# A change to a kernel

A Trainium2 kernel in raw Bass. Each change is traced through the code before it is run; then its result is given, and at the end why.

## The inputs

From the reference program:

~~~python
kernel_name = 'mk_seq_postln_d1_jaxref_r4_dfec09'
_drawn_inputs = setup_inputs
def setup_inputs(seed: int=0):
    np.random.seed(seed)
    _w = jnp.asarray
    def _L0_attn_setup():
        import jax, jax.numpy as jnp
        import numpy as np
        B, T, C = (4, 512, 256)
        NUM_HEADS = 16
        OUT_DIM = 256
        HEAD_DIM = OUT_DIM // NUM_HEADS
        key = jax.random.key(seed)
        kx, kk, kq, kv, kp = jax.random.split(key, 5)
        return {'x': jax.random.normal(kx, (B, T, C), dtype=jnp.float32), 'W_key': jax.random.normal(kk, (OUT_DIM, C), dtype=jnp.float32), 'W_query': jax.random.normal(kq, (OUT_DIM, C), dtype=jnp.float32), 'W_value': jax.random.normal(kv, (OUT_DIM, C), dtype=jnp.float32), 'W_proj': jax.random.normal(kp, (OUT_DIM, OUT_DIM), dtype=jnp.float32)}
    _L0_attn_in = _L0_attn_setup()
    def _L0_ffn_setup():
        import jax, jax.numpy as jnp
        import numpy as np
        DIM = 256
        NUM_EXPERTS = 8
        HIDDEN = 1024
        CAP_FACTOR = 2.0
        B, S = (4, 512)
        key = jax.random.key(seed)
        ks = jax.random.split(key, 6)
        scale_r = 1.0 / np.sqrt(DIM)
        scale_1 = 1.0 / np.sqrt(DIM)
        scale_2 = 1.0 / np.sqrt(HIDDEN)
        return {'x': jax.random.normal(ks[0], (B, S, DIM), dtype=jnp.float32), 'router_w': jax.random.uniform(ks[1], (NUM_EXPERTS, DIM), jnp.float32, -scale_r, scale_r), 'w1': jax.random.uniform(ks[2], (NUM_EXPERTS, DIM, HIDDEN), jnp.float32, -scale_1, scale_1), 'b1': jax.random.uniform(ks[3], (NUM_EXPERTS, HIDDEN), jnp.float32, -scale_1, scale_1), 'w2': jax.random.uniform(ks[4], (NUM_EXPERTS, HIDDEN, DIM), jnp.float32, -scale_2, scale_2), 'b2': jax.random.uniform(ks[5], (NUM_EXPERTS, DIM), jnp.float32, -scale_2, scale_2)}
    _L0_ffn_in = _L0_ffn_setup()
    _d = {'L0_attn_x': _L0_attn_in['x'], 'L0_attn_W_key': _L0_attn_in['W_key'], 'L0_attn_W_query': _L0_attn_in['W_query'], 'L0_attn_W_value': _L0_attn_in['W_value'], 'L0_attn_W_proj': _L0_attn_in['W_proj'], 'L0_ffn_router_w': _L0_ffn_in['router_w'], 'L0_ffn_w1': _L0_ffn_in['w1'], 'L0_ffn_b1': _L0_ffn_in['b1'], 'L0_ffn_w2': _L0_ffn_in['w2'], 'L0_ffn_b2': _L0_ffn_in['b2']}
    _x0 = _d['L0_attn_x']
    _d['L0_attn_x'] = jax.random.normal(jax.random.fold_in(jax.random.key(seed), 1), (8, 512, 256), dtype=_x0.dtype)
    del _x0
    return _d
def setup_inputs(seed=0):
    import zlib
    import numpy as np
    out = dict(_drawn_inputs(seed))
    spreads = {}
    factors = {'L0_ffn_b1': 8.0, 'L0_ffn_b2': 8.0}
    for name, (base, spread) in spreads.items():
        noise = np.random.default_rng([zlib.crc32(name.encode()), seed]).standard_normal(out[name].shape)
        drawn = base * np.exp(spread * noise) if base else spread * noise
        out[name] = jnp.asarray(drawn.astype(out[name].dtype))
    for name, factor in factors.items():
        out[name] = (out[name] * factor).astype(out[name].dtype)
    return out
~~~

## The kernel

This version passes the check below. Parts that the changes do not touch are left out, as marked.

~~~python
import numpy as np
import concourse.bass as bass
from concourse import mybir
from contextlib import ExitStack
F32 = mybir.dt.float32
F32R = mybir.dt.float32r
BF16 = mybir.dt.bfloat16
I32 = mybir.dt.int32
U32 = mybir.dt.uint32
ALU = mybir.AluOpType
ACT = mybir.ActivationFunctionType
AX = mybir.AxisListType
P = 128
B, T, C = 8, 512, 256
H, D = 16, 16
E, HID = 8, 1024
CAP = int(T * 2.0 / E) + 1
KC = C // P
TT = T // P
KH = HID // P
PAIRS = H // 2
GROUPS = H // 4
VW = 32
BIG_NEG = -1.0e30
EPS = 1e-5
S_SCALE = float(C) ** -1 * float(D) ** -0.5
O_SCALE = float(C) ** -0.5 * float(C) ** -0.5
K_PARTS = (0, 0, 1, 1, 0, 2)
Q_PARTS = (0, 1, 0, 1, 2, 0)
BLOCKS = len(K_PARTS) + len(Q_PARTS)
KQ = len(K_PARTS) * D
KM = KQ + 3
ST_UNITS = (((0, 0, 0),), ((0, 1, 0), (0, 3, 384)), ((0, 2, 0), (1, 2, 256)), ((1, 0, 0),), ((1, 1, 0), (1, 3, 384)))
UP = len(ST_UNITS)
ST_AT = {(h, kb): (u, c) for u, unit in enumerate(ST_UNITS) for h, kb, c in unit}
N_UNITS = [(qb, h - heads + 1, heads) for h in range(H) for qb, heads in ((3, 1), (2, 1), (1, 2), (0, 4)) if (h + 1) % heads == 0]
NU = len(N_UNITS)
N_QUARTER = NU // 4
ST_RING, N_RING, PT_RING = 2, 3, 4
STAGES = (
# ... lines 41 to 74 left out
)
NAT_LEAD = 3
HH = H // 2
EARLY = 6
ROUNDS = -(-CAP // 8)
CUTS_AT = ((B, 1), (B, 12))
ROUND_AT = [(B - 1, place) for place in (1, 2, 8, 11, 12, 16, 17, 23, 25, 26, 32, 38, 39)]
ROUND_AT += [(B, place) for place in (1, 5, 12, 16)]
STARTED = [(-2, stage, n) for stage in ("qk", "v", "stack") for n in range(4)]
STARTED += [(-1, "stack", 0), (-1, "nmcut", 0), (-1, "nm", 0)]
AV_PLACES = (4, 5, 6, 7)
BY_ACT = ("qk", "v", "nm", "ot")
BY_DVE = ("onorm", "proj", "pick", "picked")
def steps():
    for i in range(-3, B + 1):
        for g in range(4):
            nat_b, nat_0 = (4 * i + g + NAT_LEAD) // 4, (4 * i + g + NAT_LEAD) % 4 * N_QUARTER
            for k in range(10):
                if (i, g, k) == (-1, 3, 0):
                    yield "nmcut", 0, 0
                    yield "nm", 0, 0
                if 0 <= i < B:
                    yield "st", i, (2 * g) * UP + k
                if 0 <= nat_b < B:
                    for n in range(N_QUARTER * k // 10, N_QUARTER * (k + 1) // 10):
                        yield "nat", nat_b, nat_0 + n
                group = i * GROUPS + g - 1
                if k in AV_PLACES and 0 <= group < B * GROUPS:
                    yield "av", group, AV_PLACES.index(k)
                if (i, g, k) == (-2, 0, 0):
                    for stage, n in (("qk", 0), ("qk", 1), ("stack", 0), ("centre", 0), ("qk", 2), ("qk", 3), ("v", 0), ("v", 1), ("v", 2), ("v", 3)):
                        yield stage, 0, n
                if (i, g, k) == (-1, 2, 0):
                    yield "fold", 0, 0
                for gg, kk, stage, ahead, n in STAGES:
                    if (gg, kk) == (g, k) and 0 <= i + ahead < B and (i, stage, n) not in STARTED:
                        yield stage, i + ahead, n
                        if (i, stage, n) == (-1, "qk", 1):
                            yield "stack", 1, 0
                place = 10 * g + k
                if (i, place) == (B - 1, 1):
                    yield "pick", 0, 0
                if (i, place) in ROUND_AT:
                    yield "round", 0, ROUND_AT.index((i, place))
                if (i, place) in CUTS_AT:
                    yield "cut", 0, CUTS_AT.index((i, place))
                if (i, place) == (B, 17):
                    yield "picked", 0, 0
                    yield "fetch", 0, 0
def numbers(stages):
    return {x: n for n, x in enumerate(x for x in steps() if x[0] in stages)}
def pick_round(nc, link, pool, best, at, r):
    src, eight = pool[r % 2], slice(8 * r, 8 * r + 8)
    link(nc.vector.max(best[:, eight], src[:, :]))
    link(nc.vector.max_index(at[:, eight], best[:, eight], src[:, :]))
    if r + 1 < ROUNDS:
        link(nc.vector.match_replace(pool[(r + 1) % 2][:, :], best[:, eight], src[:, :], -1.0))
def weight_parts(ahead, name, slot):
    m, n = (KC, HID) if name == "w1" else (KH, C)
    both = ahead[name][:, slot, :].bitcast(F32R).rearrange("p (i m n) -> p i m n", i=2, m=m)
    return both[:, 0, :, :], both[:, 1, :, :]
def attention(nc, ctx, xt_d, x_d, wqkv_d, wp_d, wpn_d, rw_d, x1_d, acc_d, ident, scores, chosen, w1_d, w2_d, ahead):
    def sb(name, shape, dt):
        return ctx.enter_context(nc.sbuf_tensor(name, shape, dt))
    def pb(name, shape, dt=F32):
        return ctx.enter_context(nc.psum_tensor(name, shape, dt))
    def sem(name):
        return ctx.enter_context(nc.semaphore(name))
# ... lines 143 to 173 left out
    half = sb("half", [P, TT], F32)
# ... lines 175 to 184 left out
    av_ps = pb("av_ps", [P, T])
    stage_ps = [pb(f"stage_ps{n}", [P, T]) for n in range(2)]
    early = EARLY * E
    row_pool = [sb(f"row_pool{n}", [early, T], F32) for n in range(2)]
    best = sb("best", [early, 8 * ROUNDS], F32)
    best_at = sb("best_at", [early, 8 * ROUNDS], U32)
    best_f = sb("best_f", [early, 8 * ROUNDS], F32)
    base_i = sb("base_i", [P, EARLY], I32)
    w_in = sem("w_in")
    wp_in = sem("wp_in")
# ... lines 195 to 203 left out
    dve_step = sem("dve_step")
# ... lines 205 to 223 left out
    dve_ready = sem("dve_ready")
    dve_free = sem("dve_free")
# ... lines 226 to 231 left out
    scored = sem("scored")
    best_ready = sem("best_ready")
    left_in = sem("left_in")
    bases = sem("bases")
    part_d = nc.dram_tensor("part_d", [2, 2, 3, 2, P, T], BF16).ap()
    act_no, dve_no = numbers(BY_ACT), numbers(BY_DVE)
    banked = [x for x in steps() if x[0] in BY_ACT + BY_DVE]
    turn_no = {x: n for n, x in enumerate(banked)}
    def is_first(stage, b):
        return stage in ("qk", "v") and b == 0
    def stage_bank(stage, b, n):
        return st_ps[act_no[(stage, b, n)] % ST_RING] if is_first(stage, b) else stage_ps[turn_no[(stage, b, n)] % 2]
    block = ctx.enter_context(nc.Block())
    @block.sync
    def _(sp):
        def load_xt(b):
            sp.dma_start(xt[:, :, :], xt_d[:, b * T:(b + 1) * T].rearrange("(k p) n -> p k n", p=P)).then_inc(xt_in, 16)
# ... lines 249 to 251 left out
        for stage, b, n in steps():
# ... lines 253 to 270 left out
            elif stage == "stack":
# ... lines 272 to 275 left out
                for which, stack, blocks in ((0, qst, Q_PARTS), (1, kst, K_PARTS)):
                    for at, part in enumerate(blocks):
                        src = part_d[which, b % 2, part, n, :, :].rearrange("(h d) n -> d h n", d=D)
                        sp.dma_start(stack[at * D:(at + 1) * D, b % 2, HH * n:HH * (n + 1), :], src).then_inc(stack_in[n][b % 2], 16)
                if (b, n) == (B - 1, 1):
                    sp.wait_ge(x_split, B)
                    sp.wait_ge(qk_rest, 4 * B)
                    sp.dma_start(ahead["w1_raw"][:, :, :], w1_d[0].rearrange("(k p) n -> p k n", p=P)).then_inc(ahead["w1_in"], 16)
                    sp.dma_start(ahead["w2_raw"][:, :, :], w2_d[0].rearrange("(k p) n -> p k n", p=P)).then_inc(ahead["w2_in"], 16)
            elif stage == "picked":
                sp.wait_ge(best_ready, 1)
                sp.dma_start(chosen["left_f"][0:EARLY, :], best_f[:, P:P + 1]).then_inc(left_in, 16)
                sp.dma_start(chosen["left_gate"][0:EARLY, :], best[:, P:P + 1]).then_inc(left_in, 16)
            elif stage == "x1" and n == TT - 1:
                sp.wait_ge(x1_ready, TT * (b + 1))
                for dst in (x1_d, acc_d):
                    sp.dma_start(dst[b * T:(b + 1) * T, :].rearrange("(t p) n -> p t n", p=P), res[:, b % 2, :, :]).then_inc(x1_out, 16)
        sp.wait_ge(x1_out, 32 * B)
        sp.wait_ge(left_in, 32)
        sp.wait_ge(ahead["w1_in"], 16)
        sp.wait_ge(ahead["w2_in"], 16)
    @block.gpsimd
    def _(pool):
        made = [0]
        def link(ins):
            made[0] += 1
            ins.then_inc(pool_step, 1)
            pool.wait_ge(pool_step, made[0])
        link(nc.gpsimd.memset(ident[:, :], 0.0))
        link(nc.gpsimd.affine_select(out=ident[:, :], in_=ident[:, :], compare_op=ALU.not_equal, fill=1.0, base=0,
                                     pattern=[[-1, P]], channel_multiplier=1))
        nc.gpsimd.tensor_copy(ident_b[:, :], ident[:, :]).then_inc(consts, 1)
        nc.gpsimd.memset(mean_of[:, :], 1.0 / C).then_inc(rw_mean, 1)
        link(nc.gpsimd.memset(tri[:, :, :], 0.0))
        nc.gpsimd.affine_select(out=tri[:, 3, :], in_=tri[:, 3, :], compare_op=ALU.is_ge, fill=BIG_NEG, base=0,
                                pattern=[[-1, P]], channel_multiplier=1).then_inc(consts, 1)
        link(nc.gpsimd.memset(half[:, :], -0.5))
        link(nc.gpsimd.memset(zero[:, :], 0.0))
        nc.gpsimd.iota(base_i[:, :], pattern=[[T, EARLY]], base=0, channel_multiplier=0).then_inc(bases, 1)
        for stage, b, n in steps():
            if stage == "st":
                pool.wait_ge(exp_done, (b * PAIRS * UP) + n + 1)
# ... lines 318 to 321 left out
                nc.gpsimd.affine_select(out=x, in_=x, compare_op=ALU.is_ge, fill=0.0, base=0,
                                        pattern=[[0, len(tiles)], [1, P]], channel_multiplier=-1).then_inc(masked, 1)
            elif stage == "qk" and b:
                tile = 4 * b + n
# ... lines 326 to 366 left out
        for stage, b, n in steps():
# ... lines 368 to 429 left out
    def _(dve):
        made = [0]
        def link(ins):
            made[0] += 1
            ins.then_inc(dve_step, 1)
            dve.wait_ge(dve_step, made[0])
# ... lines 436 to 439 left out
        for stage, b, n in steps():
# ... lines 441 to 493 left out
            elif stage == "proj":
# ... lines 495 to 503 left out
                if n == TT - 1:
# ... lines 505 to 508 left out
                    made[0] += TT
                    dve.wait_ge(dve_step, made[0])
                    nc.vector.tensor_scalar_add(ve[:, :], mv[:, :, 1], EPS).then_inc(var_ready, 1)
            elif stage == "logit":
                u = scores[:, :, b, :]
                dve.wait_ge(dve_free, dve_no[("proj", b, TT - 1)] + 1)
                dve.wait_ge(rstd_ready, b + 1)
                link(nc.vector.tensor_reduce(out=lmax[:, :], in_=u, axis=AX.X, op=ALU.max))
                if b >= 1:
                    dve.wait_ge(lexp, b)
                link(nc.vector.tensor_tensor(lg[:, :, :], u, lmax[:, :].unsqueeze(2).to_broadcast([P, TT, E]), ALU.subtract))
                nc.vector.tensor_tensor(lg[:, :, :], lg[:, :, :], rstd[:, :].unsqueeze(2).to_broadcast([P, TT, E]), ALU.mult).then_inc(lg_ready, 1)
            elif stage == "pick":
                nc.vector.tensor_copy(row_pool[0][:, :], ps[0:early, :]).then_inc(dve_free, 1)
                dve.wait_ge(dve_free, dve_no[(stage, b, n)] + 1)
            elif stage == "round":
                pick_round(nc, link, row_pool, best, best_at, n)
                if n == ROUNDS - 1:
                    nc.vector.tensor_copy(best_f[:, :], best_at[:, :]).then_inc(best_ready, 1)
            elif stage == "picked":
                dve.wait_ge(bases, 1)
                src = ps[:, 0:2 * early].rearrange("p (a b e) -> p a b e", a=2, b=EARLY)
                link(nc.vector.tensor_tensor(chosen["tok_no"][:, 0:EARLY, :], src[:, 0, :, :],
                                             base_i[:, :].unsqueeze(2).to_broadcast([P, EARLY, E]), ALU.add))
                nc.vector.tensor_copy(chosen["gate"][:, 0:EARLY, :], src[:, 1, :, :]).then_inc(dve_free, 1)
            elif stage == "score":
                dve.wait_ge(lexp, b + 1)
                link(nc.vector.tensor_reduce(out=lsum[:, :], in_=lge[:, :, :], axis=AX.X, op=ALU.add))
                link(nc.vector.reciprocal(linv[:, :], lsum[:, :]))
                nc.vector.tensor_tensor(scores[:, :, b, :], lge[:, :, :], linv[:, :].unsqueeze(2).to_broadcast([P, TT, E]), ALU.mult).then_inc(scored, 1)
    @block.tensor
    def _(pe):
        pe.wait_ge(w_split, 1)
        for stage, b, n in steps():
# ... lines 543 to 647 left out
            elif stage == "proj":
# ... lines 649 to 653 left out
                for k in range(KC):
                    ins = nc.tensor.matmul(ps[:, 0:C + E], o_t[:, k, toks], wp[:, k, :], start=k == 0, stop=k == KC - 1)
                ins.then_inc(dve_ready, 1)
            elif stage == "pick":
                pe.wait_ge(scored, EARLY)
                for t in range(TT):
                    ins = nc.tensor.transpose(ps[0:early, t * P:(t + 1) * P],
                                              scores[:, t, 0:EARLY, :].rearrange("p b e -> p (b e)"), ident[:, :])
                ins.then_inc(dve_ready, 1)
            elif stage == "picked":
                pe.wait_ge(best_ready, 1)
                nc.tensor.transpose(ps[:, 0:early], best_f[:, 0:P], ident[0:early, 0:early])
                nc.tensor.transpose(ps[:, early:2 * early], best[:, 0:P], ident[0:early, 0:early]).then_inc(dve_ready, 1)
LEFT = B
CHUNKS = ((0, 1, 2), (3, 4, 5), (6, 7, LEFT))
NC = len(CHUNKS)
LATE = B - EARLY
JOBS = [(0, 0), (0, 1), (1, 0), (1, 1), (0, 2), (1, 2)] + [(e, c) for e in range(2, E - 1) for c in range(NC)]
JOBS += [(E - 1, c) for c in (2, 0, 1)]
NQ = len(JOBS)
H_RING, Y_RING, TOK_RING, G_RING = 3, 2, 3, 3
TURN_AT, FETCH_AT = 6, 5
SECOND_AT = ((0, 3), (0, 4))
PIECES = 4
LO_BY_POOL = 2
PICKED_AT = (2, 3)
ROUNDS_IN = (5, 6, 6)
DOWN_AT = (2, 5, 8)
def rows_of(tile):
    return B if tile == LEFT else P
def job(q):
    e, c = JOBS[q]
    return e, CHUNKS[c], sum(rows_of(j) for j in CHUNKS[c])
FIRST_JOB = {e: min(q for q in range(NQ) if JOBS[q][0] == e) for e in range(E)}
LAST_JOB = {e: max(q for q in range(NQ) if JOBS[q][0] == e) for e in range(E)}
FINISH = [((NQ - 2, 0), "load", 6), ((NQ - 2, 1), "load", 7), ((NQ - 2, 4), "norm", 6), ((NQ - 2, 7), "norm", 7),
# ... lines 690 to 692 left out
FIN_NO = {b: n for n, b in enumerate(b for _, stage, b in FINISH if stage == "load")}
FIN_OWN = 4
def low_at(stage, e, piece):
    q, m = cut_at("cut1" if stage == "low1" else "cut2", e)
    m += (2 if stage == "low1" else 3 if e > 1 else 5) + piece
    return q + m // (KH + 2), m % (KH + 2)
# ... lines 699 to 708 left out
def expert_steps():
    rounds = 0
    yield "turn", 0, 0
    yield "rows", 0, 0
    for q in range(-1, NQ):
        for m in range(KH + 2):
            if q + 1 < NQ and m < KH:
                yield "up", q + 1, m
            for e in range(1, E):
                for stage in ("cut1", "cut2"):
                    if (q, m) == cut_at(stage, e):
                        yield stage, e, 0
            if q + 1 < len(ROUNDS_IN) and (m + 1) * ROUNDS_IN[q + 1] // (KH + 1) > m * ROUNDS_IN[q + 1] // (KH + 1):
                yield "round", 0, rounds
                rounds += 1
            for at, stage, b in FINISH:
                if (q, m) == at:
                    yield stage, b, 0
            if (q, m) == PICKED_AT:
                yield "picked", 0, 0
            if m == (1 if q < 0 else TURN_AT) and q + 2 < NQ:
                yield "turn", q + 2, 0
            if m == FETCH_AT and TOK_RING <= q + 3 < NQ:
                yield "fetch", q + 3, 0
            if q >= 0 and m in DOWN_AT:
                yield "down", q, m // 3
            for e in range(1, E):
                for stage in ("low1", "low2"):
                    for piece in range(PIECES):
                        if (q, m) == low_at(stage, e, piece):
                            yield stage, e, piece
def adds_before():
    out = {}
    for q, (e, c) in enumerate(JOBS):
        for j in CHUNKS[c]:
            out[q, j] = {}
            for x in range(B + 1) if j == LEFT else (j, LEFT):
                adders = [JOBS[qq][0] for qq in range(q) if x in CHUNKS[JOBS[qq][1]]]
                out[q, j][x] = max([n + 1 for n, adder in enumerate(adders) if adder != e], default=0)
    return out
ADDS = adds_before()
def experts(nc, ctx, x1_d, acc_d, w1_d, b1_d, w2_d, b2_d, out_d, ident, scores, chosen, ahead):
    def sb(name, shape, dt):
        return ctx.enter_context(nc.sbuf_tensor(name, shape, dt))
    def sem(name):
        return ctx.enter_context(nc.semaphore(name))
    late = LATE * E
    tok_no, gate, left_f, left_gate = (chosen[n] for n in ("tok_no", "gate", "left_f", "left_gate"))
    row_pool = [sb(f"late_pool{n}", [late, T], F32) for n in range(2)]
    best = sb("late_best", [late, 8 * ROUNDS], F32)
    best_at = sb("late_best_at", [late, 8 * ROUNDS], U32)
    best_f = sb("late_best_f", [late, 8 * ROUNDS], F32)
    base_i = sb("late_base_i", [P, LATE, E], I32)
    lbase_i = sb("lbase_i", [B, E], I32)
    left_no = sb("left_no", [B, E], U32)
# ... lines 764 to 786 left out
    h_ps = [ctx.enter_context(nc.psum_tensor(f"h_ps{n}", [P, T], F32)) for n in range(H_RING)]
    y_ps = [ctx.enter_context(nc.psum_tensor(f"y_ps{n}", [P, T], F32)) for n in range(Y_RING)]
    tp_ps = [ctx.enter_context(nc.psum_tensor(f"tp_ps{n}", [P, T], F32)) for n in range(KC)]
    pick_ps = ctx.enter_context(nc.psum_tensor("pick_ps", [P, T], F32))
    rows_ready = sem("rows_ready")
    rows_taken = sem("rows_taken")
    dve_step2 = sem("dve_step2")
    bases = sem("bases2")
    best_ready = sem("best_ready2")
    best_t = sem("best_t")
    left_in = sem("left_in2")
    picked = sem("picked")
    bias_in = sem("bias_in")
    w1_in, w2_in = ahead["w1_in"], ahead["w2_in"]
    w1_top, w2_top = ahead["w1_top"], ahead["w2_top"]
# ... lines 802 to 819 left out
    def _(sp):
        def load_w1(e):
            sp.wait_ge(w1_cut, PIECES * e)
            sp.dma_start(w1_raw[:, :, :], w1_d[e].rearrange("(k p) n -> p k n", p=P)).then_inc(w1_in, 16)
        def load_w2(e):
            sp.wait_ge(w2_cut, PIECES * e)
            sp.dma_start(w2_raw[:, :, :], w2_d[e].rearrange("(k p) n -> p k n", p=P)).then_inc(w2_in, 16)
        sp.dma_start(b1[:, :, :], b1_d.rearrange("p (e m) -> p e m", e=E)).then_inc(bias_in, 16)
        sp.dma_start(b2[:, :, :], b2_d.rearrange("e c -> (e c)").rearrange("(o n) -> o n", o=1).to_broadcast([P, E * C])).then_inc(bias_in, 16)
        load_w1(1)
        load_w2(1)
        for stage, q, n in expert_steps():
            if stage == "low1" and n == PIECES - 1 and q + 1 < E:
                load_w1(q + 1)
            elif stage == "low2" and n == PIECES - 1 and q + 1 < E:
                load_w2(q + 1)
            elif stage == "load":
                at = FIN_NO[q]
                sp.wait_ge(added[q], 16 * E)
                sp.wait_ge(added[LEFT], 16 * E)
                if at >= FIN_OWN:
                    sp.wait_ge(w1_cut, PIECES * E)
                    sp.wait_ge(w2_cut, PIECES * E)
                sp.dma_start(fin[at], acc_d[q * T:(q + 1) * T, :].rearrange("(t p) n -> p t n", p=P)).then_inc(fin_in[at], 16)
            elif stage == "picked":
                sp.wait_ge(best_ready, 1)
                sp.dma_start(left_f[EARLY:B, :], best_f[:, P:P + 1]).then_inc(left_in, 16)
                sp.dma_start(left_gate[EARLY:B, :], best[:, P:P + 1]).then_inc(left_in, 16)
        sp.wait_ge(fin_out, 16 * B)
    @block.gpsimd
    def _(pool):
        def choice(e, j):
            return left_no[:, e:e + 1] if j == LEFT else tok_no[:, j, e:e + 1]
        def gather(q):
            e, tiles, _ = job(q)
            if q >= TOK_RING:
                pool.wait_ge(tp_done, KC * (q - TOK_RING + 1))
            if LEFT in tiles:
                pool.wait_ge(picked, 2)
            for at, j in enumerate(tiles):
                nc.gpsimd.indirect_dma_start(tok[q % TOK_RING][0:rows_of(j), at, :], None, x1_d[:, :],
                                             bass.IndirectOffsetOnAxis(ap=choice(e, j), axis=0)).then_inc(tok_in[q % TOK_RING], 16)
        nc.gpsimd.iota(base_i[:, :, :], pattern=[[T, LATE], [0, E]], base=EARLY * T, channel_multiplier=0).then_inc(bases, 1)
        nc.gpsimd.iota(lbase_i[:, :], pattern=[[0, E]], base=0, channel_multiplier=T).then_inc(bases, 1)
        nc.gpsimd.memset(half2[:, :], -0.5).then_inc(bases, 1)
        gather(2)
        for stage, q, n in expert_steps():
# ... lines 867 to 894 left out
        for stage, q, n in expert_steps():
# ... lines 896 to 924 left out
        def store(b, at):
            act.wait_ge(fin_done, TT * (at + 1))
            act.dma_start(out_d[b * T:(b + 1) * T, :].rearrange("(t p) n -> p t n", p=P), fin[at]).then_inc(fin_out, 16)
        for b, at in FIN_NO.items():
# ... lines 929 to 937 left out
    def _(dve):
        made = [0]
        def link(ins):
            made[0] += 1
            ins.then_inc(dve_step2, 1)
            dve.wait_ge(dve_step2, made[0])
        for stage, q, n in expert_steps():
            if stage == "turn":
                _, _, cols = job(q)
                for k in range(KC):
                    dve.wait_ge(tp_hi, KC * q + k + 1)
                    nc.vector.tensor_tensor(tt_lo[:, q % TOK_RING, k, 0:cols], tp_ps[k][:, 0:cols],
                                            tt_hi[:, q % TOK_RING, k, 0:cols].bitcast(F32), ALU.subtract).then_inc(tp_lo, 1)
            elif stage == "round":
                if n == 0:
                    dve.wait_ge(rows_ready, 1)
                    nc.vector.tensor_copy(row_pool[0][:, :], pick_ps[0:late, :]).then_inc(rows_taken, 1)
                    dve.wait_ge(rows_taken, 1)
                pick_round(nc, link, row_pool, best, best_at, n)
                if n == ROUNDS - 1:
                    nc.vector.tensor_copy(best_f[:, :], best_at[:, :]).then_inc(best_ready, 1)
            elif stage == "picked":
                dve.wait_ge(best_t, 1)
                dve.wait_ge(bases, 3)
                src = pick_ps[:, 0:2 * late].rearrange("p (a b e) -> p a b e", a=2, b=LATE)
                link(nc.vector.tensor_copy(gate[:, EARLY:B, :], src[:, 1, :, :]))
                nc.vector.tensor_tensor(tok_no[:, EARLY:B, :], src[:, 0, :, :], base_i[:, :, :], ALU.add).then_inc(picked, 1)
                dve.wait_ge(left_in, 32)
                nc.vector.tensor_tensor(left_no[:, :], left_f[:, :], lbase_i[:, :], ALU.add).then_inc(picked, 1)
            elif stage in ("low1", "low2"):
                name, raw, hi, lo, top, done = (("w1", w1_raw, w1_hi, w1_lo, w1_top, w1_cut) if stage == "low1" else
                                                ("w2", w2_raw, w2_hi, w2_lo, w2_top, w2_cut))
                dve.wait_ge(top, q + 1)
                nc.vector.tensor_tensor(piece_of(lo[q % 2], name, n), piece_of(raw, name, n),
                                        piece_of(hi[q % 2], name, n).bitcast(F32), ALU.subtract).then_inc(done, 1)
            elif stage == "up" and q >= LO_BY_POOL:
                _, _, cols = job(q)
# ... lines 975 to 1007 left out
    def _(pe):
        for stage, q, n in expert_steps():
# ... lines 1010 to 1018 left out
                                                  ident[0:rows, 0:rows])
                    ins.then_inc(tp_done, 1)
            elif stage == "rows":
                for t in range(TT):
                    ins = nc.tensor.transpose(pick_ps[0:late, t * P:(t + 1) * P], scores[:, t, EARLY:B, :].rearrange("p b e -> p (b e)"),
                                              ident[:, :])
                ins.then_inc(rows_ready, 1)
            elif stage == "picked":
                pe.wait_ge(best_ready, 1)
                nc.tensor.transpose(pick_ps[:, 0:late], best_f[:, 0:P], ident[0:late, 0:late])
                nc.tensor.transpose(pick_ps[:, late:2 * late], best[:, 0:P], ident[0:late, 0:late]).then_inc(best_t, 1)
            elif stage == "up":
                at = KH * q + n
                if n == 0:
# ... lines 1033 to 1057 left out
def build(nc, xt_d, x_d, wqkv_d, wp_d, wpn_d, rw_d, w1_d, b1_d, w2_d, b2_d, out_d):
    x1_d = nc.dram_tensor("x1", [B * T, C], F32).ap()
    acc_d = nc.dram_tensor("acc", [B * T, C], F32).ap()
    with ExitStack() as both:
        def sb(name, shape, dt):
            return both.enter_context(nc.sbuf_tensor(name, shape, dt))
        ident = sb("ident", [P, P], F32)
        scores = sb("scores", [P, TT, B, E], F32)
        chosen = {
            "tok_no": sb("tok_no", [P, B, E], U32),
            "gate": sb("gate", [P, B, E], F32),
            "left_f": sb("left_f", [B, E], F32),
            "left_gate": sb("left_gate", [B, E], F32),
        }
        ahead = {
# ... lines 1073 to 1078 left out
            "w1_top": both.enter_context(nc.semaphore("w1_top")),
            "w2_top": both.enter_context(nc.semaphore("w2_top")),
            "w1_cut": both.enter_context(nc.semaphore("w1_cut")),
            "w2_cut": both.enter_context(nc.semaphore("w2_cut")),
            "w1_in": both.enter_context(nc.semaphore("w1_in")),
            "w2_in": both.enter_context(nc.semaphore("w2_in")),
            "tok_in0": both.enter_context(nc.semaphore("tok_in0")),
            "tok_in1": both.enter_context(nc.semaphore("tok_in1")),
        }
        with ExitStack() as ctx:
            attention(nc, ctx, xt_d, x_d, wqkv_d, wp_d, wpn_d, rw_d, x1_d, acc_d, ident, scores, chosen, w1_d, w2_d, ahead)
        with ExitStack() as ctx:
            experts(nc, ctx, x1_d, acc_d, w1_d, b1_d, w2_d, b2_d, out_d, ident, scores, chosen, ahead)
def kernel(L0_attn_x, L0_attn_W_key, L0_attn_W_query, L0_attn_W_value, L0_attn_W_proj,
           L0_ffn_router_w, L0_ffn_w1, L0_ffn_b1, L0_ffn_w2, L0_ffn_b2):
    import concourse.bacc as bacc
    from concourse.bass_utils import run_bass_kernel_spmd
    x = np.asarray(L0_attn_x).reshape(B * T, C)
    wqkv = np.concatenate([np.asarray(L0_attn_W_query).T, np.asarray(L0_attn_W_key).T, np.asarray(L0_attn_W_value).T], axis=1)
    arrays = {
        "in_xt": x.T,
        "in_x": x,
        "in_wqkv": wqkv,
        "in_wp": np.asarray(L0_attn_W_proj).T,
        "in_wpn": np.asarray(L0_attn_W_proj),
        "in_rw": np.asarray(L0_ffn_router_w).T,
        "in_w1": np.asarray(L0_ffn_w1),
        "in_b1": np.asarray(L0_ffn_b1).reshape(E, KH, P).transpose(2, 0, 1).reshape(P, E * KH),
        "in_w2": np.asarray(L0_ffn_w2),
        "in_b2": np.asarray(L0_ffn_b2),
    }
    arrays = {n: np.ascontiguousarray(a) for n, a in arrays.items()}
    nc = bacc.Bacc("TRN2", target_bir_lowering=False, num_devices=1)
    args = [nc.dram_tensor(n, a.shape, mybir.dt.from_np(a.dtype), kind="ExternalInput").ap() for n, a in arrays.items()]
    out = nc.dram_tensor("out_0", (B * T, C), F32, kind="ExternalOutput").ap()
    build(nc, *args, out)
    r = run_bass_kernel_spmd(nc, [arrays], core_ids=[0])
    return r.results[0]["out_0"].reshape(B, T, C)
~~~

## The check

Each version is built for the chip and then run in the instruction-level simulator with its race detector on. The run must end, and the outputs must be finite and agree with the reference within bounds. A version can fail by a data race, a semaphore race, a deadlock, NaN or inf, wrong values, a read of memory that it has not written, or a refusal by the build. The simulator fills memory that was never written with NaN and refuses most reads of bytes that still belong to an earlier tile.

## Change 1, to the kernel above

~~~diff
--- before.py
+++ after.py
@@ -75,11 +75,14 @@
 )
 NAT_LEAD = 3
 HH = H // 2
+HALF = T // 2
+B_AT = 64
 EARLY = 6
 ROUNDS = -(-CAP // 8)
-CUTS_AT = ((B, 1), (B, 12))
-ROUND_AT = [(B - 1, place) for place in (1, 2, 8, 11, 12, 16, 17, 23, 25, 26, 32, 38, 39)]
-ROUND_AT += [(B, place) for place in (1, 5, 12, 16)]
+CUTS_AT = ((B, 4), (B, 12))
+PICK_AT = ((B - 2, 33), (B - 2, 35), (B, 3))
+ROUND_AT = [(B - 2, place) for place in (37, 39)]
+ROUND_AT += [(B - 1, place) for place in (2, 8, 11, 12, 14, 16, 18, 20, 23, 25, 27, 29, 31, 34, 37)]
 STARTED = [(-2, stage, n) for stage in ("qk", "v", "stack") for n in range(4)]
 STARTED += [(-1, "stack", 0), (-1, "nmcut", 0), (-1, "nm", 0)]
 AV_PLACES = (4, 5, 6, 7)
@@ -112,14 +115,17 @@
                         if (i, stage, n) == (-1, "qk", 1):
                             yield "stack", 1, 0
                 place = 10 * g + k
-                if (i, place) == (B - 1, 1):
+                if (i, place) == PICK_AT[0]:
+                    yield "halved", 0, 0
+                if (i, place) == PICK_AT[1]:
                     yield "pick", 0, 0
                 if (i, place) in ROUND_AT:
                     yield "round", 0, ROUND_AT.index((i, place))
                 if (i, place) in CUTS_AT:
                     yield "cut", 0, CUTS_AT.index((i, place))
-                if (i, place) == (B, 17):
+                if (i, place) == PICK_AT[2]:
                     yield "picked", 0, 0
+                    yield "joined", 0, 0
                     yield "fetch", 0, 0
 def numbers(stages):
     return {x: n for n, x in enumerate(x for x in steps() if x[0] in stages)}
@@ -129,11 +135,26 @@
     link(nc.vector.max_index(at[:, eight], best[:, eight], src[:, :]))
     if r + 1 < ROUNDS:
         link(nc.vector.match_replace(pool[(r + 1) % 2][:, :], best[:, eight], src[:, :], -1.0))
+def take_halves(nc, halves, scores, seqs):
+    n = (seqs.stop - seqs.start) * E
+    for half in range(2):
+        yield nc.vector.tensor_copy(halves[:, :, half * B_AT:half * B_AT + n],
+                                    scores[:, 2 * half:2 * half + 2, seqs, :].rearrange("p t b e -> p t (b e)"))
+def put_halves(nc, ps, halves, n, ident):
+    for t in range(2):
+        ins = nc.tensor.transpose(ps[0:B_AT + n, t * P:(t + 1) * P], halves[:, t, 0:B_AT + n], ident[:, :])
+    return ins
+def turn_halves(nc, ps, best_f, best, n, ident):
+    rows = B_AT + n
+    for row, first, last, at in ((P, 0, 1, 0), (1, P, 0, 4 * n + B_AT)):
+        for x, begin, col in ((best_f, first, 0), (best, first, n), (best, last, 3 * n), (best_f, last, 2 * n)):
+            ins = nc.tensor.transpose(ps[0:row, at + col:at + col + rows], x[:, begin:begin + row], ident[0:rows, 0:rows])
+    return ins
 def weight_parts(ahead, name, slot):
     m, n = (KC, HID) if name == "w1" else (KH, C)
     both = ahead[name][:, slot, :].bitcast(F32R).rearrange("p (i m n) -> p i m n", i=2, m=m)
     return both[:, 0, :, :], both[:, 1, :, :]
-def attention(nc, ctx, xt_d, x_d, wqkv_d, wp_d, wpn_d, rw_d, x1_d, acc_d, ident, scores, chosen, w1_d, w2_d, ahead):
+def attention(nc, ctx, xt_d, x_d, wqkv_d, wp_d, wpn_d, rw_d, x1_d, acc_d, ident, mirror, halves, scores, chosen, w1_d, w2_d, ahead):
     def sb(name, shape, dt):
         return ctx.enter_context(nc.sbuf_tensor(name, shape, dt))
     def pb(name, shape, dt=F32):
@@ -185,10 +206,18 @@
     av_ps = pb("av_ps", [P, T])
     stage_ps = [pb(f"stage_ps{n}", [P, T]) for n in range(2)]
     early = EARLY * E
-    row_pool = [sb(f"row_pool{n}", [early, T], F32) for n in range(2)]
-    best = sb("best", [early, 8 * ROUNDS], F32)
-    best_at = sb("best_at", [early, 8 * ROUNDS], U32)
-    best_f = sb("best_f", [early, 8 * ROUNDS], F32)
+    both_halves = B_AT + early
+    row_pool = [sb(f"row_pool{n}", [both_halves, HALF], F32) for n in range(2)]
+    best = sb("best", [both_halves, 8 * ROUNDS], F32)
+    best_at = sb("best_at", [both_halves, 8 * ROUNDS], U32)
+    best_f = sb("best_f", [both_halves, 8 * ROUNDS], F32)
+    sides = sb("sides", [P, 4 * early + B_AT], F32)
+    ends = sb("ends", [1, 4 * early + B_AT], F32)
+    first_side = sb("first_side", [P, early], F32)
+    no = sb("no", [P, early], F32)
+    end_gate = sb("end_gate", [1, early], F32)
+    end_side = sb("end_side", [1, early], F32)
+    end_no = sb("end_no", [1, early], F32)
     base_i = sb("base_i", [P, EARLY], I32)
     w_in = sem("w_in")
     wp_in = sem("wp_in")
@@ -232,6 +261,10 @@
     scored = sem("scored")
     best_ready = sem("best_ready")
     left_in = sem("left_in")
+    left_out = sem("left_out")
+    halved = sem("halved")
+    sides_in = sem("sides_in")
+    mirrored = sem("mirrored")
     bases = sem("bases")
     part_d = nc.dram_tensor("part_d", [2, 2, 3, 2, P, T], BF16).ap()
     act_no, dve_no = numbers(BY_ACT), numbers(BY_DVE)
@@ -283,9 +316,9 @@
                     sp.dma_start(ahead["w1_raw"][:, :, :], w1_d[0].rearrange("(k p) n -> p k n", p=P)).then_inc(ahead["w1_in"], 16)
                     sp.dma_start(ahead["w2_raw"][:, :, :], w2_d[0].rearrange("(k p) n -> p k n", p=P)).then_inc(ahead["w2_in"], 16)
             elif stage == "picked":
-                sp.wait_ge(best_ready, 1)
-                sp.dma_start(chosen["left_f"][0:EARLY, :], best_f[:, P:P + 1]).then_inc(left_in, 16)
-                sp.dma_start(chosen["left_gate"][0:EARLY, :], best[:, P:P + 1]).then_inc(left_in, 16)
+                sp.wait_ge(left_out, 2)
+                sp.dma_start(chosen["left_f"][0:EARLY, :], end_no[:, :]).then_inc(left_in, 16)
+                sp.dma_start(chosen["left_gate"][0:EARLY, :], end_gate[:, :]).then_inc(left_in, 16)
             elif stage == "x1" and n == TT - 1:
                 sp.wait_ge(x1_ready, TT * (b + 1))
                 for dst in (x1_d, acc_d):
@@ -311,7 +344,11 @@
                                 pattern=[[-1, P]], channel_multiplier=1).then_inc(consts, 1)
         link(nc.gpsimd.memset(half[:, :], -0.5))
         link(nc.gpsimd.memset(zero[:, :], 0.0))
-        nc.gpsimd.iota(base_i[:, :], pattern=[[T, EARLY]], base=0, channel_multiplier=0).then_inc(bases, 1)
+        nc.gpsimd.iota(base_i[:, :], pattern=[[T, EARLY]], base=HALF, channel_multiplier=0).then_inc(bases, 1)
+        nc.gpsimd.memset(halves[:, :, :], 0.0).then_inc(bases, 1)
+        link(nc.gpsimd.memset(mirror[:, :], 0.0))
+        nc.gpsimd.affine_select(out=mirror[:, :], in_=mirror[:, :], compare_op=ALU.not_equal, fill=1.0, base=1 - P,
+                                pattern=[[1, P]], channel_multiplier=1).then_inc(bases, 1)
         for stage, b, n in steps():
             if stage == "st":
                 pool.wait_ge(exp_done, (b * PAIRS * UP) + n + 1)
@@ -518,19 +555,44 @@
                     dve.wait_ge(lexp, b)
                 link(nc.vector.tensor_tensor(lg[:, :, :], u, lmax[:, :].unsqueeze(2).to_broadcast([P, TT, E]), ALU.subtract))
                 nc.vector.tensor_tensor(lg[:, :, :], lg[:, :, :], rstd[:, :].unsqueeze(2).to_broadcast([P, TT, E]), ALU.mult).then_inc(lg_ready, 1)
+            elif stage == "halved":
+                dve.wait_ge(bases, 3)
+                dve.wait_ge(scored, EARLY)
+                for ins in take_halves(nc, halves, scores, slice(0, EARLY)):
+                    ins.then_inc(halved, 1)
             elif stage == "pick":
-                nc.vector.tensor_copy(row_pool[0][:, :], ps[0:early, :]).then_inc(dve_free, 1)
+                nc.vector.tensor_copy(row_pool[0][:, :], ps[0:both_halves, 0:HALF]).then_inc(dve_free, 1)
                 dve.wait_ge(dve_free, dve_no[(stage, b, n)] + 1)
             elif stage == "round":
                 pick_round(nc, link, row_pool, best, best_at, n)
                 if n == ROUNDS - 1:
                     nc.vector.tensor_copy(best_f[:, :], best_at[:, :]).then_inc(best_ready, 1)
             elif stage == "picked":
-                dve.wait_ge(bases, 1)
-                src = ps[:, 0:2 * early].rearrange("p (a b e) -> p a b e", a=2, b=EARLY)
-                link(nc.vector.tensor_tensor(chosen["tok_no"][:, 0:EARLY, :], src[:, 0, :, :],
-                                             base_i[:, :].unsqueeze(2).to_broadcast([P, EARLY, E]), ALU.add))
-                nc.vector.tensor_copy(chosen["gate"][:, 0:EARLY, :], src[:, 1, :, :]).then_inc(dve_free, 1)
+                nc.vector.tensor_copy(sides[:, :], ps[:, 0:4 * early + B_AT]).then_inc(sides_in, 1)
+                nc.vector.tensor_copy(ends[:, :], ps[0:1, 4 * early + B_AT:8 * early + 2 * B_AT]).then_inc(sides_in, 1)
+            elif stage == "joined":
+                ps = stage_bank("picked", b, n)
+                second = [ps[:, at * early:(at + 1) * early] for at in range(2)]
+                gate = chosen["gate"][:, 0:EARLY, :].rearrange("p b e -> p (b e)")
+                dve.wait_ge(sides_in, 2)
+                dve.wait_ge(mirrored, 1)
+                nc.vector.tensor_tensor(first_side[:, :], sides[:, early:2 * early], second[1], ALU.is_ge).then_inc(dve_step, 1)
+                nc.vector.tensor_tensor(gate, sides[:, early:2 * early], second[1], ALU.max).then_inc(dve_step, 1)
+                nc.vector.scalar_tensor_tensor(no[:, :], sides[:, 0:early], -float(HALF), second[0], ALU.add, ALU.subtract).then_inc(dve_step, 1)
+                made[0] += 3
+                dve.wait_ge(dve_step, made[0])
+                link(nc.vector.tensor_tensor(no[:, :], no[:, :], first_side[:, :], ALU.mult))
+                link(nc.vector.tensor_tensor(no[:, :], no[:, :], second[0], ALU.add))
+                nc.vector.tensor_tensor(chosen["tok_no"][:, 0:EARLY, :], no[:, :].rearrange("p (b e) -> p b e", b=EARLY),
+                                        base_i[:, :].unsqueeze(2).to_broadcast([P, EARLY, E]), ALU.add).then_inc(dve_free, 1)
+                a_no, a_by, b_no, b_by = (ends[:, at:at + early] for at in (0, early, 2 * early + B_AT, 3 * early + B_AT))
+                nc.vector.tensor_tensor(end_side[:, :], a_by, b_by, ALU.is_ge).then_inc(dve_step, 1)
+                nc.vector.tensor_tensor(end_gate[:, :], a_by, b_by, ALU.max).then_inc(left_out, 1)
+                nc.vector.scalar_tensor_tensor(end_no[:, :], a_no, -float(HALF), b_no, ALU.add, ALU.subtract).then_inc(dve_step, 1)
+                made[0] += 2
+                dve.wait_ge(dve_step, made[0])
+                link(nc.vector.tensor_tensor(end_no[:, :], end_no[:, :], end_side[:, :], ALU.mult))
+                nc.vector.scalar_tensor_tensor(end_no[:, :], end_no[:, :], float(HALF), b_no, ALU.add, ALU.add).then_inc(left_out, 1)
             elif stage == "score":
                 dve.wait_ge(lexp, b + 1)
                 link(nc.vector.tensor_reduce(out=lsum[:, :], in_=lge[:, :, :], axis=AX.X, op=ALU.add))
@@ -656,14 +718,16 @@
                 ins.then_inc(dve_ready, 1)
             elif stage == "pick":
                 pe.wait_ge(scored, EARLY)
-                for t in range(TT):
-                    ins = nc.tensor.transpose(ps[0:early, t * P:(t + 1) * P],
-                                              scores[:, t, 0:EARLY, :].rearrange("p b e -> p (b e)"), ident[:, :])
-                ins.then_inc(dve_ready, 1)
+                pe.wait_ge(halved, 2)
+                put_halves(nc, ps, halves, early, ident).then_inc(dve_ready, 1)
             elif stage == "picked":
                 pe.wait_ge(best_ready, 1)
-                nc.tensor.transpose(ps[:, 0:early], best_f[:, 0:P], ident[0:early, 0:early])
-                nc.tensor.transpose(ps[:, early:2 * early], best[:, 0:P], ident[0:early, 0:early]).then_inc(dve_ready, 1)
+                turn_halves(nc, ps, best_f, best, early, ident).then_inc(dve_ready, 1)
+            elif stage == "joined":
+                pe.wait_ge(sides_in, 2)
+                pe.wait_ge(bases, 3)
+                nc.tensor.matmul(stage_bank("picked", b, n)[:, 0:2 * early], mirror[:, :], sides[:, 2 * early + B_AT:],
+                                 start=True, stop=True).then_inc(mirrored, 1)
 LEFT = B
 CHUNKS = ((0, 1, 2), (3, 4, 5), (6, 7, LEFT))
 NC = len(CHUNKS)
@@ -676,7 +740,7 @@
 SECOND_AT = ((0, 3), (0, 4))
 PIECES = 4
 LO_BY_POOL = 2
-PICKED_AT = (2, 3)
+PICKED_AT, JOINED_AT = (2, 3), (2, 4)
 ROUNDS_IN = (5, 6, 6)
 DOWN_AT = (2, 5, 8)
 def rows_of(tile):
@@ -726,6 +790,8 @@
                     yield stage, b, 0
             if (q, m) == PICKED_AT:
                 yield "picked", 0, 0
+            if (q, m) == JOINED_AT:
+                yield "joined", 0, 0
             if m == (1 if q < 0 else TURN_AT) and q + 2 < NQ:
                 yield "turn", q + 2, 0
             if m == FETCH_AT and TOK_RING <= q + 3 < NQ:
@@ -747,17 +813,25 @@
                 out[q, j][x] = max([n + 1 for n, adder in enumerate(adders) if adder != e], default=0)
     return out
 ADDS = adds_before()
-def experts(nc, ctx, x1_d, acc_d, w1_d, b1_d, w2_d, b2_d, out_d, ident, scores, chosen, ahead):
+def experts(nc, ctx, x1_d, acc_d, w1_d, b1_d, w2_d, b2_d, out_d, ident, mirror, halves, scores, chosen, ahead):
     def sb(name, shape, dt):
         return ctx.enter_context(nc.sbuf_tensor(name, shape, dt))
     def sem(name):
         return ctx.enter_context(nc.semaphore(name))
     late = LATE * E
     tok_no, gate, left_f, left_gate = (chosen[n] for n in ("tok_no", "gate", "left_f", "left_gate"))
-    row_pool = [sb(f"late_pool{n}", [late, T], F32) for n in range(2)]
-    best = sb("late_best", [late, 8 * ROUNDS], F32)
-    best_at = sb("late_best_at", [late, 8 * ROUNDS], U32)
-    best_f = sb("late_best_f", [late, 8 * ROUNDS], F32)
+    both_halves = B_AT + late
+    row_pool = [sb(f"late_pool{n}", [both_halves, HALF], F32) for n in range(2)]
+    best = sb("late_best", [both_halves, 8 * ROUNDS], F32)
+    best_at = sb("late_best_at", [both_halves, 8 * ROUNDS], U32)
+    best_f = sb("late_best_f", [both_halves, 8 * ROUNDS], F32)
+    sides = sb("late_sides", [P, 4 * late + B_AT], F32)
+    ends = sb("late_ends", [1, 4 * late + B_AT], F32)
+    first_side = sb("late_first_side", [P, late], F32)
+    no = sb("late_no", [P, late], F32)
+    end_gate = sb("late_end_gate", [1, late], F32)
+    end_side = sb("late_end_side", [1, late], F32)
+    end_no = sb("late_end_no", [1, late], F32)
     base_i = sb("late_base_i", [P, LATE, E], I32)
     lbase_i = sb("lbase_i", [B, E], I32)
     left_no = sb("left_no", [B, E], U32)
@@ -795,6 +869,10 @@
     best_ready = sem("best_ready2")
     best_t = sem("best_t")
     left_in = sem("left_in2")
+    left_out = sem("left_out2")
+    halved = sem("halved2")
+    sides_in = sem("sides_in2")
+    mirrored = sem("mirrored2")
     picked = sem("picked")
     bias_in = sem("bias_in")
     w1_in, w2_in = ahead["w1_in"], ahead["w2_in"]
@@ -841,10 +919,10 @@
                     sp.wait_ge(w1_cut, PIECES * E)
                     sp.wait_ge(w2_cut, PIECES * E)
                 sp.dma_start(fin[at], acc_d[q * T:(q + 1) * T, :].rearrange("(t p) n -> p t n", p=P)).then_inc(fin_in[at], 16)
-            elif stage == "picked":
-                sp.wait_ge(best_ready, 1)
-                sp.dma_start(left_f[EARLY:B, :], best_f[:, P:P + 1]).then_inc(left_in, 16)
-                sp.dma_start(left_gate[EARLY:B, :], best[:, P:P + 1]).then_inc(left_in, 16)
+            elif stage == "joined":
+                sp.wait_ge(left_out, 2)
+                sp.dma_start(left_f[EARLY:B, :], end_no[:, :]).then_inc(left_in, 16)
+                sp.dma_start(left_gate[EARLY:B, :], end_gate[:, :]).then_inc(left_in, 16)
         sp.wait_ge(fin_out, 16 * B)
     @block.gpsimd
     def _(pool):
@@ -859,7 +937,7 @@
             for at, j in enumerate(tiles):
                 nc.gpsimd.indirect_dma_start(tok[q % TOK_RING][0:rows_of(j), at, :], None, x1_d[:, :],
                                              bass.IndirectOffsetOnAxis(ap=choice(e, j), axis=0)).then_inc(tok_in[q % TOK_RING], 16)
-        nc.gpsimd.iota(base_i[:, :, :], pattern=[[T, LATE], [0, E]], base=EARLY * T, channel_multiplier=0).then_inc(bases, 1)
+        nc.gpsimd.iota(base_i[:, :, :], pattern=[[T, LATE], [0, E]], base=EARLY * T + HALF, channel_multiplier=0).then_inc(bases, 1)
         nc.gpsimd.iota(lbase_i[:, :], pattern=[[0, E]], base=0, channel_multiplier=T).then_inc(bases, 1)
         nc.gpsimd.memset(half2[:, :], -0.5).then_inc(bases, 1)
         gather(2)
@@ -941,6 +1019,8 @@
             made[0] += 1
             ins.then_inc(dve_step2, 1)
             dve.wait_ge(dve_step2, made[0])
+        for ins in take_halves(nc, halves, scores, slice(EARLY, B)):
+            ins.then_inc(halved, 1)
         for stage, q, n in expert_steps():
             if stage == "turn":
                 _, _, cols = job(q)
@@ -951,17 +1031,31 @@
             elif stage == "round":
                 if n == 0:
                     dve.wait_ge(rows_ready, 1)
-                    nc.vector.tensor_copy(row_pool[0][:, :], pick_ps[0:late, :]).then_inc(rows_taken, 1)
+                    nc.vector.tensor_copy(row_pool[0][:, :], pick_ps[0:both_halves, 0:HALF]).then_inc(rows_taken, 1)
                     dve.wait_ge(rows_taken, 1)
                 pick_round(nc, link, row_pool, best, best_at, n)
                 if n == ROUNDS - 1:
                     nc.vector.tensor_copy(best_f[:, :], best_at[:, :]).then_inc(best_ready, 1)
             elif stage == "picked":
                 dve.wait_ge(best_t, 1)
-                dve.wait_ge(bases, 3)
-                src = pick_ps[:, 0:2 * late].rearrange("p (a b e) -> p a b e", a=2, b=LATE)
-                link(nc.vector.tensor_copy(gate[:, EARLY:B, :], src[:, 1, :, :]))
-                nc.vector.tensor_tensor(tok_no[:, EARLY:B, :], src[:, 0, :, :], base_i[:, :, :], ALU.add).then_inc(picked, 1)
+                nc.vector.tensor_copy(sides[:, :], pick_ps[:, 0:4 * late + B_AT]).then_inc(sides_in, 1)
+                nc.vector.tensor_copy(ends[:, :], pick_ps[0:1, 4 * late + B_AT:8 * late + 2 * B_AT]).then_inc(sides_in, 1)
+            elif stage == "joined":
+                second = [pick_ps[:, at * late:(at + 1) * late] for at in range(2)]
+                dve.wait_ge(sides_in, 2)
+                a_no, a_by, b_no, b_by = (ends[:, at:at + late] for at in (0, late, 2 * late + B_AT, 3 * late + B_AT))
+                link(nc.vector.tensor_tensor(end_side[:, :], a_by, b_by, ALU.is_ge))
+                nc.vector.tensor_tensor(end_gate[:, :], a_by, b_by, ALU.max).then_inc(left_out, 1)
+                link(nc.vector.scalar_tensor_tensor(end_no[:, :], a_no, -float(HALF), b_no, ALU.add, ALU.subtract))
+                link(nc.vector.tensor_tensor(end_no[:, :], end_no[:, :], end_side[:, :], ALU.mult))
+                nc.vector.scalar_tensor_tensor(end_no[:, :], end_no[:, :], float(HALF), b_no, ALU.add, ALU.add).then_inc(left_out, 1)
+                dve.wait_ge(mirrored, 1)
+                link(nc.vector.tensor_tensor(first_side[:, :], sides[:, late:2 * late], second[1], ALU.is_ge))
+                link(nc.vector.tensor_tensor(gate[:, EARLY:B, :].rearrange("p b e -> p (b e)"), sides[:, late:2 * late], second[1], ALU.max))
+                link(nc.vector.scalar_tensor_tensor(no[:, :], sides[:, 0:late], -float(HALF), second[0], ALU.add, ALU.subtract))
+                link(nc.vector.tensor_tensor(no[:, :], no[:, :], first_side[:, :], ALU.mult))
+                link(nc.vector.tensor_tensor(no[:, :], no[:, :], second[0], ALU.add))
+                nc.vector.tensor_tensor(tok_no[:, EARLY:B, :], no[:, :].rearrange("p (b e) -> p b e", b=LATE), base_i[:, :, :], ALU.add).then_inc(picked, 1)
                 dve.wait_ge(left_in, 32)
                 nc.vector.tensor_tensor(left_no[:, :], left_f[:, :], lbase_i[:, :], ALU.add).then_inc(picked, 1)
             elif stage in ("low1", "low2"):
@@ -1019,14 +1113,15 @@
                                                   ident[0:rows, 0:rows])
                     ins.then_inc(tp_done, 1)
             elif stage == "rows":
-                for t in range(TT):
-                    ins = nc.tensor.transpose(pick_ps[0:late, t * P:(t + 1) * P], scores[:, t, EARLY:B, :].rearrange("p b e -> p (b e)"),
-                                              ident[:, :])
-                ins.then_inc(rows_ready, 1)
+                pe.wait_ge(halved, 2)
+                put_halves(nc, pick_ps, halves, late, ident).then_inc(rows_ready, 1)
             elif stage == "picked":
                 pe.wait_ge(best_ready, 1)
-                nc.tensor.transpose(pick_ps[:, 0:late], best_f[:, 0:P], ident[0:late, 0:late])
-                nc.tensor.transpose(pick_ps[:, late:2 * late], best[:, 0:P], ident[0:late, 0:late]).then_inc(best_t, 1)
+                turn_halves(nc, pick_ps, best_f, best, late, ident).then_inc(best_t, 1)
+            elif stage == "joined":
+                pe.wait_ge(sides_in, 2)
+                nc.tensor.matmul(pick_ps[:, 0:2 * late], mirror[:, :], sides[:, 2 * late + B_AT:],
+                                 start=True, stop=True).then_inc(mirrored, 1)
             elif stage == "up":
                 at = KH * q + n
                 if n == 0:
@@ -1062,6 +1157,8 @@
         def sb(name, shape, dt):
             return both.enter_context(nc.sbuf_tensor(name, shape, dt))
         ident = sb("ident", [P, P], F32)
+        mirror = sb("mirror", [P, P], F32)
+        halves = sb("halves", [P, 2, P], F32)
         scores = sb("scores", [P, TT, B, E], F32)
         chosen = {
             "tok_no": sb("tok_no", [P, B, E], U32),
@@ -1086,9 +1183,9 @@
             "tok_in1": both.enter_context(nc.semaphore("tok_in1")),
         }
         with ExitStack() as ctx:
-            attention(nc, ctx, xt_d, x_d, wqkv_d, wp_d, wpn_d, rw_d, x1_d, acc_d, ident, scores, chosen, w1_d, w2_d, ahead)
+            attention(nc, ctx, xt_d, x_d, wqkv_d, wp_d, wpn_d, rw_d, x1_d, acc_d, ident, mirror, halves, scores, chosen, w1_d, w2_d, ahead)
         with ExitStack() as ctx:
-            experts(nc, ctx, x1_d, acc_d, w1_d, b1_d, w2_d, b2_d, out_d, ident, scores, chosen, ahead)
+            experts(nc, ctx, x1_d, acc_d, w1_d, b1_d, w2_d, b2_d, out_d, ident, mirror, halves, scores, chosen, ahead)
 def kernel(L0_attn_x, L0_attn_W_key, L0_attn_W_query, L0_attn_W_value, L0_attn_W_proj,
            L0_ffn_router_w, L0_ffn_w1, L0_ffn_b1, L0_ffn_w2, L0_ffn_b2):
     import concourse.bacc as bacc
~~~

### Trace

1. Hunks in order.
- Constants: `HALF`=256, `B_AT`=64; `CUTS_AT` starts at (8,4); pick steps at (6,33), (6,35), (8,3); new `ROUND_AT`.
- `steps`: "halved", an earlier "pick", and "joined" between "picked" and "fetch".
- Helpers `take_halves`, `put_halves`, `turn_halves`.
- Attention buffers: half-length row pools on 112 rows, `sides`, `ends`, `no` and others; semaphores `left_out`, `halved`, `sides_in`, `mirrored`.
- SP: the leftover DMAs read `end_no`, `end_gate`.
- Pool: base 256, `halves` zeroed, `mirror` built, `bases` now reaches 3.
- DVE and PE: halved, pick, picked, joined.
- Experts: the same on `pick_ps` with n=16; the wait `bases, 3` in "picked" goes.
- `build`: `mirror` and `halves` shared.

2. Round count. `CAP`=int(512*2/8)+1=129, so `ROUNDS`=17. `ROUND_AT` has 2 entries at i=6 and 15 at i=7, which makes 17. The last index is 16, at (7,37), before "picked" at (8,3). `best` has 136 columns, all filled.

3. Is the merge correct? Two descending lists a and b: the top 129 of the union are max(a[i], b[128-i]), i=0..128. `turn_halves` takes A from column 0 and B from column 1 for the 128-row part, so B's partition p holds b[1+p]. The mirror gives b[1+127-p]=b[128-p]. For i=128, first=128 and last=0 pair a[128] with b[0]. The pairing closes.

4. Do overlapping transposes destroy needed columns? n=48, rows=112. Writes run 0..112 (A number), 48..160 (A gate), 144..256 (B gate at 208..256), 96..208 (B number at 160..208). The final writes leave 0..48 and 48..96 as A's pair, 160..208 and 208..256 as B's. `sides[:, 2 * early + B_AT:]` is 160..256, number then gate, matching `second[0]` and `second[1]`. All 256 columns are written, so the copy reads nothing unwritten. The `ends` part starts at 256 and stops at 512, exactly one 2 KiB bank. For n=16, rows=80: 0..80, 16..96, 48..128, 32..112; B's pair is at 96 and 112, total 256. Fine. TensorE writes land in issue order, per the Trainium skill's PSUM page, so the overwrites are settled.

5. Token numbers. Row half*64+be of the pool holds at column t*128+p the score of token (2*half+t)*128+p, so the local index is token minus 256*half. `no` is side*(a-256-b)+b; adding a base with `HALF` gives a when side is 1 and b+256 when 0. The end form adds 256 itself and is then used with an `lbase_i` lacking `HALF`. Both agree. Late base is 6*512+256.

6. Gap rows. Early rows 48..63 come from zeroed `halves` columns. Late rows 16..63 hold early scores or zeros, finite. No NaN enters the transposes. `row_pool` reads `ps[0:112, 0:256]`, written by two transposes of 128 columns.

7. `mirror`: value p+j-127, kept where nonzero, 1 where zero. The memset is linked before the select. `bases` gets three Pool increments; DVE "halved" and PE "joined" wait for all three. `halves` memset is therefore ahead of the copies.

8. Bank turn. "picked" is in `BY_DVE`, and its `dve_free` increment moves to the `tok_no` write in "joined". Is it still one per item and after the last bank read? Reads of `second` are the three counted by `made[0] += 3` and the linked add; all are waited first. "joined" follows "picked" with no banked item between, so counts do not shift. PE rewrites columns 0..96 only after `sides_in` is 2, which both copies raise. `gate` was awaited through `dve_step`, so anyone waiting on `dve_free` sees both.

9. Operand rules. Each DVE op has at most one PSUM tensor (`sides` SBUF against `second` PSUM); SBUF inputs start at partition 0; the matmul writes 96 fp32 columns. SP waits `left_out` 2, raised on `end_gate` and the final `end_no`. Its DMA moves 48 elements [1,48] into [6,8]; the old one moved [48,1] into the same target, also with unequal shapes.

10. Could "halved" deadlock? DVE waits `scored` 6 at (6,33), and DVE itself raises it in "score". If score of b=5 came later in the list, DVE would stop forever. `STAGES` is left out. Attention groups of b=5 end at (6,0), k=7, leaving about 26 places for norm, projection, logit and score. The unseen table leaves this open but gives no evidence against it. The wait of "fetch" on x1 rows, now at (8,3) instead of (8,17), is likewise unseen.

11. Removed wait in the experts. DVE reads `base_i` and `lbase_i`, written by Pool, and `dve.wait_ge(bases, 3)` is gone. Does anything else order them? DVE "joined" waits `mirrored`, raised by a PE matmul at (2,4). PE had before it in program order "down" of jobs 0 and 1. `LO_BY_POOL = 2` and the DVE branch `q >= LO_BY_POOL` indicate that Pool makes the low parts of jobs 0 and 1, after the iotas, and "down" must wait for those. Each Q7 core takes Pool instructions in turn and an instruction completes only when all eight cores have, per the Trainium skill's GPSIMD page, so a later Pool completion implies the iotas' completion. The chain iota, low part, PE, `mirrored`, DVE orders both reads, provided the unseen Pool lines do what the constant says. It rests on an indirect chain, the weakest in the change.

12. Late ordering elsewhere. `take_halves` rewrites `halves` in the next block; the early reads were finished before rounds could run. PE "rows" waits `halved` 2. `turn_halves` overwrites `pick_ps` after `best_ready`, later than the row copy. `late_pool` rows 0..79 match. At (2,4) "up" is listed before "joined" for both engines, so PE and DVE meet in one order. Pool, held at fetch of job 4 for `picked` 2, is held only one step longer than before; nothing printed between needs it.

13. Space: in attention the pools shrink by 2 KiB, while `sides`, `ends` and small rows add about 3 KiB and the shared pair 1.5 KiB, so growth is about 2.5 KiB. The total cannot be formed.

14. Weighing. Values, columns, counts and bank turns close. The riskiest access is DVE's read of `base_i` without `bases`, closed by `dve.wait_ge(mirrored, 1)` through PE's earlier use of Pool's work. Second is the place of "halved" relative to the unseen score step. The forecast is a pass, with a data race the likeliest failure.

Verdict before the run: it passes the check (chance of passing: 72 in 100).

### Result

The version passed the check. It also gave the right result on a Trainium2 chip.

## Why change 1 passed

A near version failed with a data race:

~~~text
PsumBankConflict: PSUM bank conflict (core 0): PE WRITE(stage_ps1) and the earlier PE WRITE(stage_ps1) both use PSUM bank 7, partitions 0-31, and nothing orders them: the earlier instruction is PE instruction #2212 and engine PE is only synchronized with PE instructions through #2201. PSUM collision: two Tensor Engine matmuls from different row tiles (stationary operands at SBUF partitions 0 and 64, tiling mode 64x128) write the same PSUM bank quadrant (partitions 0-0 and 0-127) without ordering. The PE array runs different row tiles of one tiling mode concurrently; on trn2 this is NRT error 1004 (PSUM_COLLISION) at 4 or more fp32 columns per matmul and silently wrong sums at 1-2 columns.
[cut]
~~~

From that version to this one (the hunks that bear on the fault; 7 others are left out):

~~~diff
--- before.py
+++ after.py
@@ -146,9 +146,8 @@
     return ins
 def turn_halves(nc, ps, best_f, best, n, ident):
-    b = slice(B_AT, B_AT + n)
-    for at, (rows, x) in enumerate(((slice(0, n), best_f), (slice(0, n), best), (b, best_f), (b, best))):
-        first, last = (0, P) if at < 2 else (1, 0)
-        nc.tensor.transpose(ps[:, at * n:(at + 1) * n], x[rows, first:first + P], ident[rows, rows])
-        ins = nc.tensor.transpose(ps[0:1, (4 + at) * n:(5 + at) * n], x[rows, last:last + 1], ident[rows, rows])
+    rows = B_AT + n
+    for row, first, last, at in ((P, 0, 1, 0), (1, P, 0, 4 * n + B_AT)):
+        for x, begin, col in ((best_f, first, 0), (best, first, n), (best, last, 3 * n), (best_f, last, 2 * n)):
+            ins = nc.tensor.transpose(ps[0:row, at + col:at + col + rows], x[:, begin:begin + row], ident[0:rows, 0:rows])
     return ins
 def weight_parts(ahead, name, slot):
~~~

The riskiest place is `turn_halves`. In it, all eight transposes write one bank, `stage_ps` early or `pick_ps` late, with nothing between them but issue order. The line that keeps it right is `x[:, begin:begin + row], ident[0:rows, 0:rows]`: every stationary operand starts at partition 0 and spans `rows`, 112 early and 80 late, so no transpose takes a row tile of its own.

The near version used `b = slice(B_AT, B_AT + n)` and `x[rows, first:first + P]`, so the second half's operands started at partition 64. Its message names "stationary operands at SBUF partitions 0 and 64, tiling mode 64x128" writing the same bank quadrant without ordering; the output "partitions 0-0 and 0-127" suits a one-row transpose followed by a 128-row one, likely the first of the `b` group. The rule is in the message and in the Trainium skill's PSUM page: different row tiles may not write one bank at the same time.

The price of full-height operands is that each output is `rows` wide and covers unwanted columns. The order of columns 0, n, 3n, 2n overwrites those that fall on wanted columns, leaving A's pair at 0 and B's pair at 2n + 64, which `sides[:, 2 * early + B_AT:]` reads.

The trace in hindsight. The forecast was right, but no step tested row tiles, where the near version failed. Step 4 decided the columns, and its recount holds; its "TensorE writes land in issue order" is too broad: the PSUM page excepts different row tiles, and safety here comes from all operands starting at partition 0.

Step 13 holds on a recount. Two pools of 512 fp32 become two of 256, 4 KiB down to 2 KiB per partition, so "the pools shrink by 2 KiB" is right, and "growth is about 2.5 KiB" fits `sides` 1024, `ends` 1024, five small buffers 960 and the shared 1536 bytes: 4544 less 2048 is 2496, so the sum stands. No number is false.

Steps 10 and 11 rested on left-out lines; the pass settles the deadlock doubt and, in the simulator, the `base_i` ordering.

To carry over. When several transposes or matmuls write the same PSUM bank quadrant, compare the start partitions and heights of their stationary operands: issue order suffices unless they are different row tiles of one tiling mode. If operands are widened to share a row tile, recount which output columns survive the overlaps.
